# A change to a kernel

A Trainium2 kernel in raw Bass for eight cores. Each change is traced through the code before it is run; then its result is given, and at the end why.

## The inputs

From the reference program:

~~~python
kernel_name = 'mk_sandwich_d1_jaxref_1024_4a10fc'
def setup_inputs(seed: int = 0):
    np.random.seed(seed)
    _w = jnp.asarray
    def _L0_attn_setup():
        import jax, jax.numpy as jnp
        import numpy as np
        B, S, HID = (4, 1024, 1024)
        H, D = (16, 64)
        NEG_INF = -10000000000.0
        def rope_alternate(inputs, position, min_timescale=1.0, max_timescale=10000.0):
            d = inputs.shape[-1]
            half = d // 2
            fraction = 2.0 * jnp.arange(half, dtype=jnp.float32) / d
            timescale = min_timescale * (max_timescale / min_timescale) ** fraction
            sinusoid = position[:, :, None, None] / timescale
            sin, cos = (jnp.sin(sinusoid), jnp.cos(sinusoid))
            first, second = jnp.split(inputs, 2, axis=-1)
            return jnp.concatenate([(first * cos - second * sin).astype(inputs.dtype), (second * cos + first * sin).astype(inputs.dtype)], axis=-1)
        key = jax.random.key(seed)
        k1, k2, k3 = jax.random.split(key, 3)
        x = jax.random.normal(k1, (B, S, HID), dtype=jnp.float32)
        wqkv = jax.random.normal(k2, (HID, 3 * H * D), dtype=jnp.float32) * (1.0 / np.sqrt(HID))
        wo = jax.random.normal(k3, (H * D, HID), dtype=jnp.float32) * (1.0 / np.sqrt(H * D))
        return {'x': x, 'wqkv': wqkv, 'wo': wo}
    _L0_attn_in = _L0_attn_setup()
    def _L0_ffn_setup():
        import jax, jax.numpy as jnp
        import numpy as np
        HIDDEN = 1024
        INNER = 4096
        def _weight_quant(w):
            scale = 1.0 / jnp.clip(jnp.mean(jnp.abs(w)), 1e-05)
            wq = jnp.clip(jnp.round(w * scale), -1.0, 1.0) / scale
            return w + jax.lax.stop_gradient(wq - w)
        def _act_quant(x):
            scale = 127.0 / jnp.clip(jnp.max(jnp.abs(x), axis=-1, keepdims=True), 1e-05)
            xq = jnp.clip(jnp.round(x * scale), -128.0, 127.0) / scale
            return x + jax.lax.stop_gradient(xq - x)
        def _bitlinear(x, w):
            return jnp.einsum('bsi,oi->bso', _act_quant(x), _weight_quant(w))
        key = jax.random.key(seed)
        k0, k1, k2, k3 = jax.random.split(key, 4)
        x = jax.random.normal(k0, (4, 2048, HIDDEN), dtype=jnp.float32)
        w_gate = jax.random.normal(k1, (INNER, HIDDEN), dtype=jnp.float32) / np.sqrt(HIDDEN)
        w_up = jax.random.normal(k2, (INNER, HIDDEN), dtype=jnp.float32) / np.sqrt(HIDDEN)
        w_down = jax.random.normal(k3, (HIDDEN, INNER), dtype=jnp.float32) / np.sqrt(INNER)
        return {'x': x, 'w_gate': w_gate, 'w_up': w_up, 'w_down': w_down}
    _L0_ffn_in = _L0_ffn_setup()
    _d = {
        "L0_attn_x": _L0_attn_in["x"],
        "L0_attn_wqkv": _L0_attn_in["wqkv"],
        "L0_attn_wo": _L0_attn_in["wo"],
        "L0_ffn_w_gate": _L0_ffn_in["w_gate"],
        "L0_ffn_w_up": _L0_ffn_in["w_up"],
        "L0_ffn_w_down": _L0_ffn_in["w_down"],
    }
    _x0 = _d["L0_attn_x"]
    _d["L0_attn_x"] = jax.random.normal(jax.random.fold_in(jax.random.key(seed), 1), (4, 4096, 1024), dtype=_x0.dtype)
    del _x0
    return _d
~~~

## The kernel

This version passes the check below. Parts that the changes do not touch are left out, as marked.

~~~python
import numpy as np
import ml_dtypes
from contextlib import ExitStack
import concourse.bass as bass
import concourse.mybir as mybir
from concourse.bass_utils import run_bass_kernel_spmd
F32 = mybir.dt.float32
BF16 = mybir.dt.bfloat16
FP8 = mybir.dt.float8e4
AF = mybir.ActivationFunctionType
ALU = mybir.AluOpType
AX = mybir.AxisListType.X
B, S, DM, H, DH, INNER = 4, 4096, 1024, 16, 64, 4096
NT = 2048
NKB = S // 128
EPS = 1e-5
MAGIC = 12582912.0
PI = 3.14159274
C1 = 6.28125
C2 = 0.0019353071795864769
# ... lines 21 to 26 stand in the diff
    M_ORDER += chunks[:3] + ([(s_ - 1, None)] if s_ else []) + chunks[3:]
M_ORDER += [(3, None)]
NM = len(M_ORDER)
NG = 40
def rows_at(h, s_):
    return NM * h + M_ORDER.index((s_, None)) + 1
def group(n):
# ... lines 34 to 49 stand in the diff
    x_h = nc.dram_tensor("xp", [S, DM], F32, kind="ExternalInput")
    wk_h = nc.dram_tensor("wk", [DM, DM], F32, kind="ExternalInput")
    wq_h = nc.dram_tensor("wq", [DM, DM], F32, kind="ExternalInput")
    wv_h = nc.dram_tensor("wv", [DM, DM], F32, kind="ExternalInput")
    wo_h = nc.dram_tensor("wo", [DM, DM], F32, kind="ExternalInput")
    wg_h = nc.dram_tensor("wgt", [DM, INNER], F32, kind="ExternalInput")
    wu_h = nc.dram_tensor("wut", [DM, INNER], F32, kind="ExternalInput")
    wd_h = nc.dram_tensor("wdt", [INNER, DM], F32, kind="ExternalInput")
    mask_h = nc.dram_tensor("masks", [128, 512], BF16, kind="ExternalInput")
    pos_h = nc.dram_tensor("pos", [128, 1024], F32, kind="ExternalInput")
    frac_h = nc.dram_tensor("frac", [128, 1], F32, kind="ExternalInput")
    idn_h = nc.dram_tensor("ident", [128, 128], BF16, kind="ExternalInput")
    zero_h = nc.dram_tensor("zeros", [2, NT], BF16, kind="ExternalInput")
    out_h = nc.dram_tensor("out", [NT, DM], F32, kind="ExternalOutput")
# ... lines 64 to 74 stand in the diff
    acc = esP.enter_context(nc.psum_tensor("acc", [128, 512], F32))
    mp = [esP.enter_context(nc.psum_tensor("mp%d" % i, [128, 512], F32))
          for i in range(3)]
    esP.close()
    esP = ExitStack()
    esP.enter_context(nc.psum_tensor("sp_acc", [128, 2560], F32))
    mt = [esP.enter_context(nc.psum_tensor("mt%d" % i, [128, 1024], BF16))
          for i in range(3)]
    esP.close()
    lp = es.enter_context(nc.psum_tensor("lp", [128, 2048], F32))
    cp = es.enter_context(nc.psum_tensor("cp", [128, 1024], F32))
    dp = es.enter_context(nc.psum_tensor("dp", [128, 1024], F32))
    def sbuf(stack, name, shape, dt):
# ... lines 88 to 96 stand in the diff
    cc = sbuf(es, "cc", [128, 2], F32)
    esW = ExitStack()
    wt = sbuf(esW, "wt", [128, 2 * 2048], F32)
    esW.close()
    woS = sbuf(es, "woS", [128, 8 * 1024], BF16)
    esA = ExitStack()
    wkS = sbuf(esA, "wkS", [128, 8 * 1024], BF16)
    wqS = sbuf(esA, "wqS", [128, 8 * 1024], BF16)
    wvS = sbuf(esA, "wvS", [128, 8 * 1024], BF16)
    xin = sbuf(esA, "xin", [128, 4 * 1024], F32)
    xn = sbuf(esA, "xn", [128, 4 * 1024], BF16)
    xnT = sbuf(esA, "xnT", [128, 2 * 4096], BF16)
# ... lines 109 to 126 left out
    wgS = sbuf(es, "wgS", [128, 8 * 4096], FP8)
    wuS = sbuf(es, "wuS", [128, 8 * 4096], FP8)
    wdS = sbuf(es, "wdS", [128, 32 * 1024], FP8)
    w8S = [wgS, wuS, wdS]
# ... lines 131 to 141 stand in the diff
    nm = sbuf(esB, "nm", [128, 4], F32)
    tri = sbuf(esB, "tri", [128, 4 * 66], BF16)
    esB.close()
# ... lines 145 to 169 left out
    esC.close()
    def sem(name):
# ... lines 172 to 183 stand in the diff
    d_wt = [sem("d_wt0"), sem("d_wt1")]
    d_wu = [sem("d_wu0"), sem("d_wu1")]
# ... lines 186 to 191 stand in the diff
    d_wo = sem("d_wo")
    d_ct = [sem("d_ct0"), sem("d_ct1")]
# ... lines 194 to 197 left out
    g_cst = sem("g_cst")
# ... lines 199 to 202 left out
    g_kb = sem("g_kb")
    g_w8 = sem("g_w8")
    g_cn = sem("g_cn")
    g_r1 = sem("g_r1")
    g_r2 = sem("g_r2")
    g_r3 = sem("g_r3")
# ... lines 209 to 214 stand in the diff
    s_silu = sem("s_silu")
    s_qt = sem("s_qt")
    v_mv = sem("v_mv")
    v_xn = sem("v_xn")
    v_kr = sem("v_kr")
    v_qr = sem("v_qr")
    v_rot = sem("v_rot")
    v_wsum = sem("v_wsum")
    v_wsc = sem("v_wsc")
    v_m = sem("v_m")
    v_hl = sem("v_hl")
    v_rl = sem("v_rl")
# ... lines 227 to 236 left out
    v_dr = sem("v_dr")
    v_out = sem("v_out")
# ... lines 239 to 245 stand in the diff
    t_o = sem("t_o")
    t_g = sem("t_g")
    t_u = sem("t_u")
    t_dn = sem("t_dn")
    def weight_src(n):
        wi, r = divmod(n, 16)
        if wi < 2:
            src = w_in[wi].ap()[(r // 2) * 128:(r // 2 + 1) * 128,
                                (r % 2) * 2048:(r % 2 + 1) * 2048]
        else:
            src = w_in[2].ap()[r * 256:(r + 1) * 256, :].rearrange(
                "(a p) f -> p a f", p=128)
        return src, wi, r * 2048
    def wt_half(n):
        if n < 32:
            return wt[:, (n % 2) * 2048:(n % 2 + 1) * 2048]
# ... lines 262 to 282 stand in the diff
            e.wait_ge(v_rot, n + 1)
            if r < 4:
                dst = bass.AP(kt_h, g * 256 * S + c * 512,
                              [[S, 128], [128 * S, 2], [1, 512]])
                src = bass.AP(kst, p * 1024, [[4096, 128], [512, 2], [1, 512]])
            else:
                dst = bass.AP(qt_h, g * 256 * NT + c * 256,
                              [[NT, 128], [128 * NT, 2], [1, 256]])
                src = bass.AP(kst, p * 1024, [[4096, 128], [512, 2], [1, 256]])
            e.dma_start(dst, src).then_inc(d_ks[p], 16)
        for t in range(4):
# ... lines 294 to 309 stand in the diff
            e.wait_ge(d_ks[p], 16 * 2 * NCH)
# ... lines 311 to 317 stand in the diff
            if h >= 3:
                e.wait_ge(t_pv, NG * (h - 2))
            for half in range(2):
                r0 = (2 * g + half) * 128 + j * 32
                e.dma_start(kT[b][half * 32:half * 32 + 32, :],
                            kt_h.ap()[r0:r0 + 32, :]).then_inc(d_k[b], 16)
                e.dma_start(qT[b][half * 32:half * 32 + 32, :],
                            qt_h.ap()[r0:r0 + 32, :]).then_inc(d_k[b], 16)
            e.dma_start(qT[b][64:66, :], zero_h.ap()).then_inc(d_k[b], 16)
        def load_v(p):
# ... lines 328 to 346 stand in the diff
            e.dma_start(rb[:], bass.AP(rl_h, h * NT, [[0, 64], [1, NT]])
                        ).then_inc(d_rb, 16)
        def store_ctx(h):
            e.wait_ge(g_cn, h + 1)
# ... lines 351 to 362 stand in the diff
            sums(h, 1)
            if h > 0:
# ... lines 365 to 370 stand in the diff
                load_v(h // 2 + 2)
        spread(H - 1)
        store_ctx(H - 1)
        e.wait_ge(d_ctx, 16 * H)
# ... lines 375 to 385 left out
        for i in range(-1, 18):
# ... lines 387 to 404 left out
            if 0 <= i < 16:
                if i >= 2:
                    e.wait_ge(t_dn, i - 1)
                for qh in range(4):
                    e.wait_ge(v_hq, 4 * i + qh + 1)
                    e.dma_start_transpose(
                        bass.AP(hqT, (i % 2) * 4096 + qh * 1024,
                                [[8192, 128], [128, 8], [1, 128]]),
                        hq[:, qh * 1024:(qh + 1) * 1024]).then_inc(d_hqT, 16)
        e.wait_ge(d_out[0], 16 * 8)
        e.wait_ge(d_out[1], 16 * 8)
# ... lines 416 to 422 stand in the diff
            e.dma_start(bass.AP(w_s, 0, [[8192, 128], [1024, 8], [1, 1024]]),
                        w.ap().rearrange("(a p) f -> p a f", p=128)
                        ).then_inc(done, 16)
        load_wx(wk_h, wkS, d_wk)
        def rstd(n, mv, o, rs, done):
            e.tensor_scalar(rs[:, o + 1:o + 2], mv[:, o + 1:o + 2], EPS, None,
                            ALU.add).then_inc(g_ve, 1)
            e.wait_ge(g_ve, n + 1)
            e.tensor_tensor(rs[:, o:o + 1], rs[:, o + 1:o + 2], cc[:, 0:1],
                            ALU.pow).then_inc(done, 1)
# ... lines 433 to 439 left out
        for i in range(2):
            a = ang[:, i * 1024:(i + 1) * 1024]
            e.tensor_scalar(a, pos[:], inv[:, 0:1], i * PI / 2, ALU.mult,
                            ALU.add).then_inc(g_an, 1)
            e.wait_ge(g_an, 6 * i + 1)
            e.tensor_scalar(trn[:], a, 0.15915494309189535, MAGIC, ALU.mult,
                            ALU.add).then_inc(g_an, 1)
            e.wait_ge(g_an, 6 * i + 2)
            e.tensor_scalar(tq[:], trn[:], -MAGIC, -C1, ALU.add,
                            ALU.mult).then_inc(g_an, 1)
            e.wait_ge(g_an, 6 * i + 3)
            e.tensor_tensor(a, a, tq[:], ALU.add).then_inc(g_an, 1)
            e.wait_ge(g_an, 6 * i + 4)
            e.tensor_scalar(tq[:], trn[:], -MAGIC, -C2, ALU.add,
                            ALU.mult).then_inc(g_an, 1)
            e.wait_ge(g_an, 6 * i + 5)
            e.tensor_tensor(a, a, tq[:], ALU.add).then_inc(g_an, 1)
# ... lines 457 to 462 left out
        e.wait_ge(t_v, NKB)
        e.wait_ge(s_ve, NKB)
        e.wait_ge(v_rot, 8 * NCH)
        for p in range(4):
# ... lines 467 to 475 stand in the diff
        def load_w(n):
            src = weight_src(n)[0]
# ... lines 478 to 493 stand in the diff
        def divide(h):
# ... lines 495 to 506 stand in the diff
            ternary(3 * h + 1)
            ternary(3 * h + 2)
        e.dma_start(bass.AP(woS, 0, [[8192, 128], [1024, 8], [1, 1024]]),
                    wo_h.ap().rearrange("(p r) f -> r p f", r=128)
                    ).then_inc(d_wo, 16)
        divide(H - 1)
        e.wait_ge(d_ctx, 16 * H)
        for i in range(-1, 18):
# ... lines 515 to 521 left out
            if 0 <= k < 16:
# ... lines 523 to 526 left out
                e.drain()
                e.tensor_tensor(rs3[:, 2:3], rs3[:, 1:2], cc[:, 0:1],
                                ALU.pow)
                e.drain()
                e.tensor_tensor(rs3[:, 0:1], rs3[:, 2:3], sdv[:, o:o + 1],
                                ALU.mult).then_inc(g_r3, 1)
    def program_scalar(e):
        def load_w(n):
            if n >= 2:
                e.wait_ge(s_ws, n - 1)
            e.dma_start(wt_half(n), weight_src(n)[0]).then_inc(d_wt[n % 2], 16)
        def weight_sum(n):
            e.wait_ge(d_wt[n % 2], 16 * (n // 2 + 1))
# ... lines 540 to 547 stand in the diff
            e.dma_start(val_h.ap()[:, t * 1040:(t + 1) * 1040],
                        vst[:, p * 1040:(p + 1) * 1040]).then_inc(d_vs[p], 16)
        def values(t):
            p, j = t % 2, t % 4
            e.wait_ge(t_v, t + 1)
            if t >= 2:
# ... lines 554 to 564 stand in the diff
                         ang[:, i * 1024:(i + 1) * 1024],
# ... lines 566 to 575 left out
        e.wait_ge(g_cst, 1)
# ... lines 577 to 588 stand in the diff
            if h >= 2:
                e.wait_ge(g_cn, h - 1)
            e.activation(st[h % 2][0:65, s_ * 512:(s_ + 1) * 512],
# ... lines 592 to 597 stand in the diff
            e.wait_ge(t_qk, n + 1)
            if n >= 3:
                e.wait_ge(t_pv, n - 2)
            e.activation(
                bass.AP(pt, (n % 3) * 1024 + o,
                        [[3072, 128], [512, 2], [1, 512 - o]]),
                bass.AP(sp, (n % 2) * 1024 + o,
                        [[2048, 128], [512, 2], [1, 512 - o]]),
# ... lines 606 to 611 stand in the diff
            for c in range(8):
# ... lines 613 to 625 left out
    def program_vector(e):
        def stats(t):
# ... lines 628 to 635 left out
            e.drain()
# ... lines 637 to 661 stand in the diff
                e.wait_ge(t_q, 4 * c + j + 1)
# ... lines 663 to 672 stand in the diff
            e.tensor_tensor(a, fs, cs, ALU.mult)
            e.tensor_tensor(b, sf, sn, ALU.mult).then_inc(read, 1)
            if n >= 4:
                e.wait_ge(d_ks[p], 16 * (n // 4))
            e.drain()
# ... lines 678 to 682 left out
            e.drain().then_inc(v_rot, 1)
# ... lines 684 to 686 left out
        for c in range(NCH):
            for r in range(8):
                if c + 1 < NCH and r % 2 == 0:
                    stats(4 * (c + 1) + r // 2)
                if c == 0 and r == 0:
                    e.wait_ge(d_tab, 16 * 32)
# ... lines 693 to 717 stand in the diff
            e.wait_ge(t_m, n + 1)
            if c is None:
                e.tensor_copy(qT[h % 3][64:66, i * 512:(i + 1) * 512],
                              mt[n % 3][64:66, 0:512]).then_inc(v_m, 1)
            else:
                j, s_ = i % 4, i // 4
                w = 512 if i % 2 or c < i // 2 else 256
                if i % 4 == 0 and c == 0:
                    e.drain()
                e.reduce_max(mc[:, j * 8 + c:j * 8 + c + 1],
                             mp[n % 3][:, 0:w], axis=AX).then_inc(v_m, 1)
                if j == 3 and c == i // 2:
                    e.drain()
                    for a in range(2):
                        e.reduce_max(
# ... lines 733 to 735 left out
                            axis=AX, negate=True)
                    e.drain()
                    e.tensor_copy(bass.AP(tri, 64, [[264, 128], [66, 4]]),
                                  nm[:])
                    e.drain()
                    e.tensor_tensor(bass.AP(tri, 65, [[264, 128], [66, 4]]),
# ... lines 742 to 748 stand in the diff
        e.wait_ge(d_ctx, 16 * H)
        def stats_of(src, o, bs, mv, done):
            e.bn_stats(bs[:, 0:6], src[:, o:o + 512])
            e.bn_stats(bs[:, 6:12], src[:, o + 512:o + 1024])
            e.drain()
            e.bn_aggr(mv[:], bs[:]).then_inc(done, 1)
# ... lines 755 to 757 left out
        def front2(j):
# ... lines 759 to 761 left out
            e.tensor_scalar(x1, cp[:], mv1[:, 0:1], rs1[:, 0:1],
                            ALU.subtract, ALU.mult).then_inc(v_or, 1)
            e.wait_ge(d_xr[j % 2], 16 * (j // 2 + 1))
            e.drain()
            e.tensor_add(x1, x1, xr[:, (j % 2) * 1024:(j % 2 + 1) * 1024]
                         ).then_inc(v_x1, 1)
            e.drain()
            stats_of(x1b, o, bs2, mv2, v_mv2)
        def front3(j):
# ... lines 771 to 775 left out
            e.drain()
            e.reduce_max(qs[:, 0:1], zb[:], axis=AX,
                         apply_absolute_value=True)
            e.drain()
            e.tensor_scalar(qs[:, 1:2], qs[:, 0:1], 1e-5, None, ALU.max)
            e.drain()
# ... lines 782 to 784 left out
            e.drain().then_inc(v_sgu, 1)
            e.tensor_scalar(qs[:, 3:4], qs[:, 2:3], 127.0, None, ALU.mult)
            e.drain()
# ... lines 788 to 791 left out
            e.drain()
# ... lines 793 to 797 left out
        def last2(k):
# ... lines 799 to 803 left out
            e.tensor_scalar(ob, dp[:], mv3[:, 0:1], rs3[:, 0:1],
                            ALU.subtract, ALU.mult).then_inc(v_dr, 1)
            e.drain()
            e.tensor_add(ob, ob, x1b[:, (k % 4) * 1024:(k % 4 + 1) * 1024]
                         ).then_inc(v_out, 1)
        def h_chunk(i, c):
# ... lines 810 to 813 left out
            e.scalar_tensor_tensor(
# ... lines 815 to 817 left out
                ALU.mult, ALU.mult).then_inc(v_h, 1)
        def h_max(half):
            e.drain()
# ... lines 821 to 823 left out
        def h_quant(i):
            o = (i % 4) * 2
            e.drain()
            e.tensor_max(hs[:, 2:3], hs[:, 0:1], hs[:, 1:2])
            e.drain()
            e.tensor_scalar(hs[:, 3:4], hs[:, 2:3], 1e-5, None, ALU.max)
            e.drain()
# ... lines 831 to 833 left out
            e.drain()
            e.tensor_scalar(hs[:, 5:6], hs[:, 4:5], 127.0, None,
                            ALU.mult).then_inc(v_hsc, 1)
# ... lines 837 to 840 left out
            for qh in range(4):
                e.wait_ge(s_qt, 4 * i + qh + 1)
                e.tensor_scalar(hq[:, qh * 1024:(qh + 1) * 1024],
                                hbuf[:, qh * 1024:(qh + 1) * 1024],
                                MAGIC, None, ALU.subtract).then_inc(v_hq, 1)
            e.drain()
# ... lines 847 to 871 left out
        for k in (14, 15):
            last1(k)
# ... lines 874 to 930 stand in the diff
            i, c = M_ORDER[r]
            k, q = kT[h % 3], qT[h % 3]
            if n >= 3:
                e.wait_ge(v_m, n - 2)
            if c is None:
                e.wait_ge(v_hl, 4 * h + i + 1)
                for j in range(4):
                    x = e.transpose(mt[n % 3][0:66, j * 128:(j + 1) * 128],
                                    tri[:, j * 66:(j + 1) * 66], idn[:])
                x.then_inc(t_m, 1)
                return
            if r == 0:
# ... lines 943 to 950 stand in the diff
                             start=False, stop=True)
            x.then_inc(t_m, 1)
        def scores(n):
            h, s_, m = group(n)
            k, q = kT[h % 3], qT[h % 3]
            j = max(0, m - 4 * s_)
            if m == 0:
                e.wait_ge(v_m, rows_at(h, s_))
            if n >= 2:
                e.wait_ge(s_exp, n - 1)
            for a in range(2):
# ... lines 962 to 969 stand in the diff
                                 msk[:, a * 128:(a + 1) * 128], start=False,
                                 stop=True)
            x.then_inc(t_qk, 1)
        def context(n):
            h, s_, m = group(n)
            o = max(0, m - 4 * s_) * 128
            if m == 0 and h % 2 == 0 and s_ == 0:
                e.wait_ge(d_v[h // 2 % 2], 16 * (h // 4 + 1))
            if m == 0 and n > 0:
                e.wait_ge(s_ev, 4 * h + s_)
            e.wait_ge(s_exp, n + 1)
            for a in range(2):
# ... lines 982 to 988 stand in the diff
            x.then_inc(t_pv, 1)
# ... lines 990 to 992 left out
        for n in range(NG * H):
            if n + 1 < NG * H:
# ... lines 995 to 1004 left out
        e.wait_ge(s_ev, 4 * H)
# ... lines 1006 to 1017 left out
        def gate_up(ti):
            e.wait_ge(d_xqT, 16 * (ti + 1))
            for c in range(8):
# ... lines 1021 to 1023 left out
                for w, o, done in ((wgS, 0, t_g), (wuS, 1024, t_u)):
# ... lines 1025 to 1031 left out
                    i.then_inc(done, 1)
# ... lines 1033 to 1046 left out
        e.wait_ge(g_w8, NWT)
# ... lines 1048 to 1120 left out
~~~

## The check

Each version is built for the chip and then run in the instruction-level simulator with its race detector on. The run must end, and the outputs must be finite and agree with the reference within bounds. A version can fail by a data race, a semaphore race, a deadlock, NaN or inf, wrong values, a read of memory that it has not written, or a refusal by the build. The simulator fills memory that was never written with NaN and refuses most reads of bytes that still belong to an earlier tile.

## Change 1, to the kernel above

~~~diff
--- before.py
+++ after.py
@@ -21,6 +21,8 @@
 MASKED = -8e10
 NCH = 8
 NWT = 48
+NWA = 24
+NWB = 4 * (NWT - NWA)
 M_ORDER = []
 for s_ in range(4):
     chunks = [(4 * s_ + j, c) for j in range(4) for c in range((4 * s_ + j) // 2 + 1)]
@@ -34,16 +36,21 @@
     h, r = divmod(n, NG)
     s_ = 0 if r < 4 else 1 if r < 12 else 2 if r < 24 else 3
     return h, s_, r - 2 * s_ * (s_ + 1)
+COST = [0.0]
+for r_ in range(NG):
+    s_, m_ = group(r_)[1:]
+    COST.append(COST[-1] + (4.0 if m_ < 4 * s_ else 4.5 - (m_ - 4 * s_)))
 def maxima_at(n):
     h, r = divmod(n, NG)
     if h == 0 and r < 24:
         s_ = group(n)[1]
         a, b, r0, k = rows_at(0, s_), rows_at(0, s_ + 1), 2 * s_ * (s_ + 1), 4 * s_ + 4
-        return a + (b - a) * (r - r0) // k
-    if h == 0:
-        a = rows_at(0, 3)
-        return a + (2 * NM - a) * (r - 24) // 16
-    return min(NM * (h + 1) + NM * r // NG, NM * H)
+    elif h == 0:
+        a, b, r0, k = rows_at(0, 3), 2 * NM, 24, 16
+    else:
+        a, b, r0, k = NM * (h + 1), NM * (h + 2), 0, NG
+    done = (COST[r] - COST[r0]) / (COST[r0 + k] - COST[r0])
+    return min(a + int((b - a) * done), NM * H)
 def build_nc():
     nc = bass.Bass("TRN2", target_bir_lowering=False)
     es = ExitStack()
@@ -64,11 +71,15 @@
     kt_h = nc.dram_tensor("kt", [8 * 128, S], BF16, kind="Internal")
     qt_h = nc.dram_tensor("qt", [8 * 128, NT], BF16, kind="Internal")
     val_h = nc.dram_tensor("v", [128, NKB * 1040], BF16, kind="Internal")
+    ls_h = nc.dram_tensor("ls", [H, NT], F32, kind="Internal")
     rl_h = nc.dram_tensor("rl", [H, NT], F32, kind="Internal")
+    ws_h = nc.dram_tensor("ws", [3, 128], F32, kind="Internal")
     ctx_h = nc.dram_tensor("ctx", [128, 8 * NT], BF16, kind="Internal")
     w_in = [wg_h, wu_h, wd_h]
     esP = ExitStack()
-    pj = esP.enter_context(nc.psum_tensor("pj", [128, 4096], F32))
+    pj = esP.enter_context(nc.psum_tensor("pj", [128, 3072], F32))
+    tp = [esP.enter_context(nc.psum_tensor("tp%d" % i, [128, 1024], BF16))
+          for i in range(2)]
     esP.close()
     esP = ExitStack()
     sp = esP.enter_context(nc.psum_tensor("sp", [128, 2048], F32))
@@ -88,9 +99,10 @@
         return stack.enter_context(nc.sbuf_tensor(name, shape, dt))
     idn = sbuf(es, "idn", [128, 128], BF16)
     msk = sbuf(es, "msk", [128, 512], BF16)
-    onesf = sbuf(es, "onesf", [128, 128], F32)
-    wsum = sbuf(es, "wsum", [128, NWT], F32)
-    wst3 = sbuf(es, "wst3", [128, 4], F32)
+    wsum = sbuf(es, "wsum", [128, NWA + NWB], F32)
+    wpt = sbuf(es, "wpt", [128, 4], F32)
+    wal = sbuf(es, "wal", [128, 3 * 128], F32)
+    wtot = sbuf(es, "wtot", [128, 4], F32)
     wsc = sbuf(es, "wsc", [128, 4], F32)
     wm = sbuf(es, "wm", [128, 4], F32)
     wm127 = sbuf(es, "wm127", [128, 4], F32)
@@ -131,11 +143,12 @@
     esB = ExitStack()
     kT = [sbuf(esB, "kT%d" % i, [128, S], BF16) for i in range(3)]
     qT = [sbuf(esB, "qT%d" % i, [128, NT], BF16) for i in range(3)]
-    vP = [sbuf(esB, "vP%d" % i, [128, NKB * 130], BF16) for i in range(2)]
+    vP = [sbuf(esB, "vP%d" % i, [128, NKB * 130 + 64], BF16) for i in range(2)]
     pt = sbuf(esB, "pt", [128, 3 * 1024], BF16)
     st = [sbuf(esB, "st%d" % i, [128, NT], F32) for i in range(2)]
-    lg = sbuf(esB, "lg", [128, 512], F32)
-    rg = sbuf(esB, "rg", [128, 512], F32)
+    lg = sbuf(esB, "lg", [128, 2 * 16], F32)
+    rg = sbuf(esB, "rg", [128, 2 * 16], F32)
+    wb = sbuf(esB, "wb", [128, 2 * 512], F32)
     rb = sbuf(esB, "rb", [64, NT], F32)
     cn = sbuf(esB, "cn", [64, NT], BF16)
     mc = sbuf(esB, "mc", [128, 32], F32)
@@ -172,12 +185,12 @@
         return es.enter_context(nc.semaphore(name))
     d_frac = sem("d_frac")
     d_pos = sem("d_pos")
-    d_cst = sem("d_cst")
+    d_idn = sem("d_idn")
+    d_msk = sem("d_msk")
     d_wk = sem("d_wk")
     d_wq = sem("d_wq")
     d_wv = sem("d_wv")
     d_x = [sem("d_x%d" % i) for i in range(4)]
-    d_xt = [sem("d_xt0"), sem("d_xt1")]
     d_tab = sem("d_tab")
     d_ks = [sem("d_ks%d" % i) for i in range(4)]
     d_vs = [sem("d_vs0"), sem("d_vs1")]
@@ -186,6 +199,10 @@
     d_k = [sem("d_k%d" % i) for i in range(3)]
     d_v = [sem("d_v0"), sem("d_v1")]
     d_l = [sem("d_l0"), sem("d_l1")]
+    d_lg = [sem("d_lg0"), sem("d_lg1")]
+    d_wb = [sem("d_wb0"), sem("d_wb1")]
+    d_wp = sem("d_wp")
+    d_wa = sem("d_wa")
     d_rl = sem("d_rl")
     d_rb = sem("d_rb")
     d_ctx = sem("d_ctx")
@@ -209,6 +226,8 @@
     s_inv = sem("s_inv")
     s_tab = sem("s_tab")
     s_ws = sem("s_ws")
+    s_wb = sem("s_wb")
+    s_xt = sem("s_xt")
     s_ve = sem("s_ve")
     s_exp = sem("s_exp")
     s_ev = sem("s_ev")
@@ -239,7 +258,7 @@
     t_k = sem("t_k")
     t_q = sem("t_q")
     t_v = sem("t_v")
-    t_ws = sem("t_ws")
+    t_tp = sem("t_tp")
     t_m = sem("t_m")
     t_qk = sem("t_qk")
     t_pv = sem("t_pv")
@@ -262,21 +281,13 @@
         return bass.AP(wt, (n % 2) * 2048, [[4096, 128], [1024, 2], [1, 1024]])
     def program_sync(e):
         e.dma_start(frac[:], frac_h.ap()).then_inc(d_frac, 16)
+        e.dma_start(idn[:], idn_h.ap()).then_inc(d_idn, 16)
         def load_x(t):
             if t >= 4:
                 e.wait_ge(v_xn, t - 3)
             e.dma_start(xin[:, (t % 4) * 1024:(t % 4 + 1) * 1024],
                         x_h.ap()[t * 128:(t + 1) * 128, :]
                         ).then_inc(d_x[t % 4], 16)
-        def turn(t):
-            c, j = divmod(t, 4)
-            e.wait_ge(v_xn, t + 1)
-            if c >= 2:
-                e.wait_ge(t_v, 4 * (c - 1))
-            e.dma_start_transpose(
-                bass.AP(xnT, (c % 2) * 4096 + j * 128,
-                        [[8192, 128], [512, 8], [1, 128]]),
-                xn[:, j * 1024:(j + 1) * 1024]).then_inc(d_xt[c % 2], 16)
         def store_rot(n):
             c, r = divmod(n, 8)
             g, p = r % 4, n % 4
@@ -294,16 +305,13 @@
             load_x(t)
         e.dma_start(pos[:], pos_h.ap()).then_inc(d_pos, 16)
         for t in range(4):
-            turn(t)
             load_x(t + 4)
-        e.dma_start(idn[:], idn_h.ap()).then_inc(d_cst, 16)
-        e.dma_start(msk[:], mask_h.ap()).then_inc(d_cst, 16)
+        e.dma_start(msk[:], mask_h.ap()).then_inc(d_msk, 16)
         for c in range(NCH):
             for r in range(8):
                 store_rot(8 * c + r)
                 if r % 2 == 0 and c + 1 < NCH:
                     t = 4 * (c + 1) + r // 2
-                    turn(t)
                     if t + 4 < NKB:
                         load_x(t + 4)
         for p in range(4):
@@ -311,7 +319,7 @@
         e.wait_ge(d_vs[0], 16 * 2 * NCH)
         e.wait_ge(d_vs[1], 16 * 2 * NCH)
         e.wait_ge(t_v, NKB)
-        e.wait_ge(s_ws, NWT)
+        e.wait_ge(s_ws, NWA)
         def load_kq(h):
             g, j = divmod(h, 4)
             b = h % 3
@@ -328,19 +336,34 @@
             if p >= 2:
                 e.wait_ge(t_pv, 2 * NG * (p - 1))
             e.dma_start(
-                bass.AP(vP[p % 2], 0, [[NKB * 130, 128], [130, NKB], [1, 130]]),
+                bass.AP(vP[p % 2], 0, [[NKB * 130 + 64, 128], [130, NKB], [1, 130]]),
                 bass.AP(val_h, p * 130, [[NKB * 1040, 128], [1040, NKB], [1, 130]])
             ).then_inc(d_v[p % 2], 16)
         def sums(h, s_):
             e.wait_ge(s_ev, 4 * h + s_ + 1)
-            e.dma_start(lg[32 * (h % 2) + s_:32 * (h % 2) + s_ + 1, :],
+            e.dma_start(ls_h.ap()[h:h + 1, s_ * 512:(s_ + 1) * 512],
                         st[h % 2][64:65, s_ * 512:(s_ + 1) * 512]
                         ).then_inc(d_l[h % 2], 16)
+        def load_sums(h):
+            p = h % 2
+            e.wait_ge(d_l[p], 64 * (h // 2 + 1))
+            if h >= 2:
+                e.wait_ge(v_rl, h - 1)
+            e.dma_start(lg[:, p * 16:(p + 1) * 16],
+                        bass.AP(ls_h, h * NT, [[16, 128], [1, 16]])
+                        ).then_inc(d_lg[p], 16)
+        def scale_sums(n):
+            e.wait_ge(v_wsum, n + 1)
+            e.dma_start(bass.AP(ws_h, 0, [[1, 128], [128, 3]]), wpt[:, 0:3]
+                        ).then_inc(d_wp, 16)
+            e.wait_ge(d_wp, 16 * (n + 1))
+            e.dma_start(wal[:], bass.AP(ws_h, 0, [[0, 128], [1, 384]])
+                        ).then_inc(d_wa, 16)
         def spread(h):
             e.wait_ge(v_rl, h + 1)
-            r0 = 32 * (h % 2)
-            e.dma_start(bass.AP(rl_h, h * NT, [[512, 4], [1, 512]]),
-                        rg[r0:r0 + 4, :]).then_inc(d_rl, 16)
+            e.dma_start(bass.AP(rl_h, h * NT, [[16, 128], [1, 16]]),
+                        rg[:, (h % 2) * 16:(h % 2) * 16 + 16]
+                        ).then_inc(d_rl, 16)
             e.wait_ge(d_rl, 16 * (h + 1))
             if h > 0:
                 e.wait_ge(g_cn, h)
@@ -351,12 +374,16 @@
             e.dma_start(ctx_h.ap()[(h % 2) * 64:(h % 2) * 64 + 64,
                                    (h // 2) * NT:(h // 2 + 1) * NT],
                         cn[:]).then_inc(d_ctx, 16)
+        e.wait_ge(g_kb, 1)
         load_kq(0)
         load_kq(1)
         load_v(0)
+        scale_sums(0)
         load_kq(2)
         load_v(1)
         for h in range(H):
+            if h == 4:
+                scale_sums(1)
             sums(h, 0)
             if h > 0:
                 spread(h - 1)
@@ -365,6 +392,7 @@
                 store_ctx(h - 1)
             sums(h, 2)
             sums(h, 3)
+            load_sums(h)
             if h + 3 < H:
                 load_kq(h + 3)
             if h % 2 == 1 and h // 2 + 2 < 8:
@@ -416,7 +444,6 @@
     def program_gpsimd(e):
         e.memset(cc[:, 0:1], -0.5)
         e.memset(cc[:, 1:2], MAGIC)
-        e.memset(onesf[:], 1.0)
         e.memset(bass.AP(vst, 64, [[2080, 128], [65, 32], [1, 1]]), 1.0)
         e.drain().then_inc(g_cst, 1)
         def load_wx(w, w_s, done):
@@ -467,9 +494,14 @@
             e.wait_ge(d_ks[p], 16 * 2 * NCH)
         e.wait_ge(d_vs[0], 16 * 2 * NCH)
         e.wait_ge(d_vs[1], 16 * 2 * NCH)
-        e.wait_ge(s_ws, NWT)
+        e.wait_ge(s_ws, NWA)
         for b in range(3):
-            e.memset(kT[b][64:66, :], 1.0)
+            e.memset(kT[b][64:128, :], 1.0)
+            e.drain()
+            e.memset(qT[b][64:128, :], 0.0)
+            e.drain()
+        for b in range(2):
+            e.memset(vP[b][:, NKB * 130:NKB * 130 + 64], 0.0)
             e.drain()
         e.memset(tri[:], 0.0)
         e.drain().then_inc(g_kb, 1)
@@ -478,16 +510,24 @@
             e.dma_start(wt_half(n), src).then_inc(d_wu[n % 2], 16)
         def ternary(n):
             src, wi, o = weight_src(n)
-            w = wt[:, (n % 2) * 2048:(n % 2 + 1) * 2048]
             e.wait_ge(d_wu[n % 2], 16 * (n // 2 + 1))
-            e.tensor_scalar(w, w, wsc[:, wi:wi + 1], MAGIC, ALU.mult, ALU.add)
-            e.drain()
-            e.tensor_scalar(w, w, MAGIC + 1.0, MAGIC - 1.0, ALU.min, ALU.max)
-            e.drain()
-            e.tensor_scalar(w, w, -MAGIC, 1.0, ALU.add, ALU.mult)
-            e.drain()
-            e.tensor_copy(w8S[wi][:, o:o + 2048], w,
-                          saturate=False).then_inc(g_w8, 1)
+            w = [wt[:, i:i + 512] for i in range((n % 2) * 2048,
+                                                 (n % 2) * 2048 + 2048, 512)]
+            for i in range(4):
+                e.tensor_scalar(w[i], w[i], wsc[:, wi:wi + 1], MAGIC,
+                                ALU.mult, ALU.add)
+            e.drain()
+            for i in range(4):
+                e.tensor_scalar(w[i], w[i], MAGIC + 1.0, MAGIC - 1.0, ALU.min,
+                                ALU.max)
+            e.drain()
+            for i in range(4):
+                e.tensor_scalar(w[i], w[i], -MAGIC, 1.0, ALU.add, ALU.mult)
+            e.drain()
+            for i in range(4):
+                x = e.tensor_copy(w8S[wi][:, o + i * 512:o + (i + 1) * 512],
+                                  w[i], saturate=False)
+            x.then_inc(g_w8, 1)
             e.drain()
             if n + 2 < NWT:
                 load_w(n + 2)
@@ -495,12 +535,17 @@
             e.wait_ge(d_rb, 16 * (h + 1))
             if h > 0:
                 e.wait_ge(d_ctx, 16 * h)
-            e.tensor_tensor(cn[:], st[h % 2][0:64, :], rb[:],
-                            ALU.mult).then_inc(g_cn, 1)
+            for i in range(0, NT, 512):
+                x = e.tensor_tensor(cn[:, i:i + 512], st[h % 2][0:64, i:i + 512],
+                                    rb[:, i:i + 512], ALU.mult)
+            x.then_inc(g_cn, 1)
+            e.drain()
         e.wait_ge(v_wsc, 1)
         load_w(0)
         load_w(1)
         for h in range(H):
+            if h == 5:
+                e.wait_ge(v_wsc, 2)
             ternary(3 * h)
             if h > 0:
                 divide(h - 1)
@@ -540,8 +585,18 @@
             e.drain()
             e.activation(wab[:], wt[:, (n % 2) * 2048:(n % 2 + 1) * 2048],
                          AF.Abs, accum_out=wsum[:, n:n + 1]).then_inc(s_ws, 1)
-            if n + 2 < NWT:
+            if n + 2 < NWA:
                 load_w(n + 2)
+        def turned(t):
+            c, j = divmod(t, 4)
+            e.wait_ge(t_tp, t + 1)
+            if c >= 2:
+                e.wait_ge(t_v, 4 * (c - 1))
+            e.activation(
+                bass.AP(xnT, (c % 2) * 4096 + j * 128,
+                        [[8192, 128], [512, 8], [1, 128]]),
+                bass.AP(tp[t % 2], 0, [[1024, 128], [128, 8], [1, 128]]),
+                AF.Copy).then_inc(s_xt, 1)
         def store_v(t):
             p = t % 2
             e.wait_ge(s_ve, t + 1)
@@ -554,11 +609,14 @@
                 e.wait_ge(d_vs[p], 16 * (t // 2))
             e.activation(
                 bass.AP(vst, p * 1040, [[2080, 128], [65, 16], [1, 64]]),
-                bass.AP(pj, j * 1024, [[4096, 128], [64, 16], [1, 64]]),
+                bass.AP(pj, (2 + j) % 3 * 1024,
+                        [[3072, 128], [64, 16], [1, 64]]),
                 AF.Copy).then_inc(s_ve, 1)
         e.wait_ge(d_frac, 16)
         e.activation(inv[:], frac[:], AF.Exp,
                      scale=-9.210340371976184).then_inc(s_inv, 1)
+        for t in range(4):
+            turned(t)
         for i in range(2):
             e.wait_ge(g_red, i + 1)
             e.activation(tab[:, i * 1024:(i + 1) * 1024],
@@ -577,12 +635,16 @@
         load_w(0)
         load_w(1)
         for c in range(NCH):
-            for n in range(6 * c, 6 * c + 6):
-                weight_sum(n)
+            for j in range(3):
+                weight_sum(3 * c + j)
+                if c + 1 < NCH:
+                    turned(4 * c + 4 + j)
             for t in range(4 * c, 4 * c + 4):
                 values(t)
                 if t > 0:
                     store_v(t - 1)
+                if t == 4 * c and c + 1 < NCH:
+                    turned(4 * c + 7)
         store_v(NKB - 1)
         def evacuate(h, s_):
             e.wait_ge(t_pv, NG * h + 2 * (s_ + 1) * (s_ + 2))
@@ -592,6 +654,24 @@
                          acc[0:65, :], AF.Copy).then_inc(s_ev, 1)
         e.wait_ge(d_vs[0], 16 * 2 * NCH)
         e.wait_ge(d_vs[1], 16 * 2 * NCH)
+        def load_wb(x):
+            n, q = NWA + x // 4, x % 4
+            src = weight_src(n)[0]
+            src = src[:, q * 512:(q + 1) * 512] if n < 32 else \
+                src[:, q // 2, q % 2 * 512:q % 2 * 512 + 512]
+            e.dma_start(wb[:, x % 2 * 512:x % 2 * 512 + 512], src
+                        ).then_inc(d_wb[x % 2], 16)
+        def piece_sum(x):
+            if x > 0:
+                e.wait_ge(s_wb, x)
+            if x + 1 < NWB:
+                load_wb(x + 1)
+            e.wait_ge(d_wb[x % 2], 16 * (x // 2 + 1))
+            w = wb[:, x % 2 * 512:x % 2 * 512 + 512]
+            e.activation(w, w, AF.Abs, accum_out=wsum[:, NWA + x:NWA + x + 1]
+                         ).then_inc(s_wb, 1)
+        e.wait_ge(g_kb, 1)
+        load_wb(0)
         for n in range(NG * H):
             h, s_, m = group(n)
             o = max(0, m - 4 * s_) * 128
@@ -606,6 +686,8 @@
                 AF.Exp, scale=0.125).then_inc(s_exp, 1)
             if m == 0 and n > 0:
                 evacuate(h if s_ else h - 1, (s_ - 1) % 4)
+            if n % 2 == 1 and n // 2 < NWB:
+                piece_sum(n // 2)
         evacuate(H - 1, 3)
         for i in range(16):
             e.wait_ge(v_sgu, i + 1)
@@ -637,25 +719,25 @@
             e.bn_aggr(mva[:, p * 2:p * 2 + 2],
                       bsa[:, p * 12:p * 12 + 12]).then_inc(v_mv, 1)
         def normalise(t):
-            p, c = t % 2, t // 4
+            p = t % 2
             x = (t % 4) * 1024
             e.wait_ge(g_rs, t + 1)
-            if c >= 1:
-                e.wait_ge(d_xt[(c - 1) % 2], 64 * ((c - 1) // 2 + 1))
+            if t >= 4:
+                e.wait_ge(t_tp, t - 3)
             e.tensor_scalar(xn[:, x:x + 1024], xin[:, x:x + 1024],
                             mva[:, p * 2:p * 2 + 1], rsa[:, p * 2:p * 2 + 1],
                             ALU.subtract, ALU.mult).then_inc(v_xn, 1)
         def rotate(c, r):
             n, p = 8 * c + r, r % 4
             j = r % 4
+            b = r % 3 * 1024
             if r < 4:
                 e.wait_ge(t_k, 4 * c + j + 1)
                 w, read = 512, v_kr
                 cs = bass.AP(cosT, c * 512, [[S, 128], [0, 2], [1, 512]])
                 sn = bass.AP(sinT, c * 512, [[S, 128], [0, 2], [1, 512]])
-                fs = bass.AP(pj, j * 1024, [[4096, 128], [512, 2], [1, 512]])
-                sf = bass.AP(pj, j * 1024 + 512,
-                             [[4096, 128], [-512, 2], [1, 512]])
+                fs = bass.AP(pj, b, [[3072, 128], [512, 2], [1, 512]])
+                sf = bass.AP(pj, b + 512, [[3072, 128], [-512, 2], [1, 512]])
                 a = bass.AP(t1, 0, [[1024, 128], [512, 2], [1, 512]])
                 b = bass.AP(t2, 0, [[1024, 128], [512, 2], [1, 512]])
             else:
@@ -663,10 +745,10 @@
                 w, read = 256, v_qr
                 cs = bass.AP(cosT, c * 512, [[S, 128], [0, 2], [256, 2], [1, 128]])
                 sn = bass.AP(sinT, c * 512, [[S, 128], [0, 2], [256, 2], [1, 128]])
-                fs = bass.AP(pj, j * 1024,
-                             [[4096, 128], [512, 2], [128, 2], [1, 128]])
-                sf = bass.AP(pj, j * 1024 + 512,
-                             [[4096, 128], [-512, 2], [128, 2], [1, 128]])
+                fs = bass.AP(pj, b,
+                             [[3072, 128], [512, 2], [128, 2], [1, 128]])
+                sf = bass.AP(pj, b + 512,
+                             [[3072, 128], [-512, 2], [128, 2], [1, 128]])
                 a = bass.AP(t1, 0, [[1024, 128], [512, 2], [128, 2], [1, 128]])
                 b = bass.AP(t2, 0, [[1024, 128], [512, 2], [128, 2], [1, 128]])
             e.drain()
@@ -693,25 +775,33 @@
                 rotate(c, r)
                 if c + 1 < NCH and r % 2 == 0:
                     normalise(4 * (c + 1) + r // 2)
-        e.wait_ge(s_ws, NWT)
-        e.reduce_sum(wst3[:, 0:3],
-                     bass.AP(wsum, 0, [[NWT, 128], [16, 3], [1, 16]]),
-                     axis=AX)
-        e.memset(wst3[:, 3:4], 0.0)
-        e.drain().then_inc(v_wsum, 1)
-        e.wait_ge(t_ws, 1)
-        e.tensor_scalar(wm[:], pj[:, 0:4], 1.0 / (INNER * DM), 1e-5, ALU.mult,
-                        ALU.max)
-        e.drain()
-        e.reciprocal(wsc[:], wm[:]).then_inc(v_wsc, 1)
-        e.tensor_scalar(wm127[:], wm[:], 1.0 / 127.0, None, ALU.mult)
+        def weight_scales(n):
+            e.wait_ge(d_wa, 16 * (n + 1))
+            e.reduce_sum(wtot[:, 0:3],
+                         bass.AP(wal, 0, [[384, 128], [128, 3], [1, 128]]),
+                         axis=AX)
+            e.drain()
+            e.tensor_scalar(wm[:, 0:3], wtot[:, 0:3], 1.0 / (INNER * DM),
+                            1e-5, ALU.mult, ALU.max)
+            e.drain()
+            e.reciprocal(wsc[:, 0:3], wm[:, 0:3])
+            e.tensor_scalar(wm127[:, 0:3], wm[:, 0:3], 1.0 / 127.0, None,
+                            ALU.mult)
+            e.drain().then_inc(v_wsc, 1)
+        def partition_sums(cols):
+            for i, (a, b) in enumerate(cols):
+                e.reduce_sum(wpt[:, i:i + 1], wsum[:, a:b], axis=AX)
+            e.drain().then_inc(v_wsum, 1)
+        e.wait_ge(s_ws, NWA)
+        partition_sums(((0, 16), (16, 24), (16, 24)))
         e.wait_ge(g_kb, 1)
         def reciprocals(h):
-            r0 = 32 * (h % 2)
-            e.wait_ge(d_l[h % 2], 64 * (h // 2 + 1))
+            p = h % 2
+            e.wait_ge(d_lg[p], 16 * (h // 2 + 1))
             if h >= 2:
                 e.wait_ge(d_rl, 16 * (h - 1))
-            e.reciprocal(rg[r0:r0 + 4, :], lg[r0:r0 + 4, :]).then_inc(v_rl, 1)
+            e.reciprocal(rg[:, p * 16:(p + 1) * 16],
+                         lg[:, p * 16:(p + 1) * 16]).then_inc(v_rl, 1)
         for n in range(NM * H):
             h, r = divmod(n, NM)
             i, c = M_ORDER[r]
@@ -742,7 +832,14 @@
                                     nm[:],
                                     bass.AP(tri, 64, [[264, 128], [66, 4]]),
                                     ALU.subtract).then_inc(v_hl, 1)
-            if h >= 2 and r == 12:
+            if n == NM:
+                weight_scales(0)
+            if h == 5 and r == 40:
+                e.wait_ge(s_wb, NWB)
+                partition_sums(((0, 16), (16, 56), (56, 120)))
+            if h == 5 and r == 70:
+                weight_scales(1)
+            if h >= 2 and r == 24:
                 reciprocals(h - 2)
         reciprocals(H - 2)
         reciprocals(H - 1)
@@ -874,57 +971,91 @@
             last2(k)
     def program_tensor(e):
         e.wait_ge(d_wk, 16)
+        def turn(t):
+            e.wait_ge(v_xn, t + 1)
+            if t >= 2:
+                e.wait_ge(s_xt, t - 1)
+            for k in range(8):
+                o = (t % 4) * 1024 + k * 128
+                i = e.transpose(tp[t % 2][:, k * 128:(k + 1) * 128],
+                                xn[:, o:o + 128], idn[:])
+            i.then_inc(t_tp, 1)
         def project(w, rhs, o, col, width):
             for k in range(8):
                 i = e.matmul(pj[:, o:o + width],
                              w[:, k * 1024 + col:k * 1024 + col + 128],
                              rhs(k), start=(k == 0), stop=(k == 7))
             return i
+        e.wait_ge(d_idn, 16)
+        for t in range(4):
+            turn(t)
+        e.wait_ge(d_wk, 16)
         for c in range(NCH):
             x0 = (c % 2) * 4096
-            e.wait_ge(d_xt[c % 2], 64 * (c // 2 + 1))
+            e.wait_ge(s_xt, 4 * (c + 1))
             def all_tokens(k):
                 return xnT[:, x0 + k * 512:x0 + (k + 1) * 512]
             def own_tokens(k):
                 return bass.AP(xnT, x0 + k * 512,
                                [[8192, 128], [256, 2], [1, 128]])
-            for g in range(4):
-                if c > 0:
-                    e.wait_ge(s_ve, 4 * (c - 1) + g + 1)
+            def keys(g):
+                if g < 3 and c > 0:
+                    e.wait_ge(s_ve, 4 * (c - 1) + g + 2)
+                elif g == 3:
+                    e.wait_ge(v_kr, 4 * c + 1)
                 for half in range(2):
-                    i = project(wkS, all_tokens, g * 1024 + half * 512,
+                    i = project(wkS, all_tokens, g % 3 * 1024 + half * 512,
                                 g * 256 + half * 128, 512)
                 i.then_inc(t_k, 1)
-            if c == 0:
-                e.wait_ge(d_wq, 16)
-            for g in range(4):
-                e.wait_ge(v_kr, 4 * c + g + 1)
+            def queries(g):
+                if g < 3:
+                    e.wait_ge(v_kr, 4 * c + g + 2)
+                else:
+                    e.wait_ge(v_qr, 4 * c + 1)
                 for half in range(2):
-                    i = project(wqS, own_tokens, g * 1024 + half * 512,
+                    i = project(wqS, own_tokens,
+                                (4 + g) % 3 * 1024 + half * 512,
                                 g * 256 + half * 128, 256)
                 i.then_inc(t_q, 1)
-            if c == 0:
-                e.wait_ge(d_wv, 16)
-            for j in range(4):
-                e.wait_ge(v_qr, 4 * c + j + 1)
+            def values(j):
+                if j < 3:
+                    e.wait_ge(v_qr, 4 * c + j + 2)
+                else:
+                    e.wait_ge(s_ve, 4 * c + 1)
                 for half in range(2):
+                    o = (8 + j) % 3 * 1024 + half * 512
                     for k in range(8):
                         i = e.matmul(
-                            pj[:, j * 1024 + half * 512:
-                               j * 1024 + (half + 1) * 512],
+                            pj[:, o:o + 512],
                             xnT[:, x0 + k * 512 + j * 128:
                                 x0 + k * 512 + (j + 1) * 128],
                             wvS[:, k * 1024 + half * 512:
                                 k * 1024 + (half + 1) * 512],
                             start=(k == 0), stop=(k == 7))
                 i.then_inc(t_v, 1)
-        e.wait_ge(v_wsum, 1)
-        e.wait_ge(g_cst, 1)
+            def turn_next(j):
+                if c + 1 < NCH:
+                    turn(4 * (c + 1) + j)
+            for g in range(3):
+                keys(g)
+            turn_next(0)
+            keys(3)
+            if c == 0:
+                e.wait_ge(d_wq, 16)
+            queries(0)
+            turn_next(1)
+            queries(1)
+            queries(2)
+            turn_next(2)
+            queries(3)
+            if c == 0:
+                e.wait_ge(d_wv, 16)
+            values(0)
+            turn_next(3)
+            for j in range(1, 4):
+                values(j)
         e.wait_ge(s_ve, NKB)
-        e.matmul(pj[:, 0:4], onesf[:], wst3[:], start=True,
-                 stop=True).then_inc(t_ws, 1)
-        e.wait_ge(v_wsc, 1)
-        e.wait_ge(d_cst, 32)
+        e.wait_ge(d_msk, 16)
         e.wait_ge(g_kb, 1)
         def maxima(n):
             h, r = divmod(n, NM)
@@ -943,8 +1074,8 @@
                 e.wait_ge(d_k[h % 3], 80 * (h // 3 + 1))
             last = c == i // 2
             w = 512 if i % 2 or not last else 256
-            x = e.matmul(mp[n % 3][:, 0:w], q[0:66, i * 128:(i + 1) * 128],
-                         k[0:66, c * 512:c * 512 + w], start=True,
+            x = e.matmul(mp[n % 3][:, 0:w], q[:, i * 128:(i + 1) * 128],
+                         k[:, c * 512:c * 512 + w], start=True,
                          stop=not last)
             if last:
                 x = e.matmul(mp[n % 3][:, w - 256:w], idn[:], msk[:, 256:512],
@@ -962,8 +1093,8 @@
                 kb = 2 * m + a
                 o = (n % 2) * 1024 + a * 512
                 x = e.matmul(sp[:, o + j * 128:o + 512],
-                             k[0:66, kb * 128:(kb + 1) * 128],
-                             q[0:66, s_ * 512 + j * 128:(s_ + 1) * 512],
+                             k[:, kb * 128:(kb + 1) * 128],
+                             q[:, s_ * 512 + j * 128:(s_ + 1) * 512],
                              start=True, stop=m < 4 * s_)
                 if m >= 4 * s_:
                     x = e.matmul(sp[:, o + j * 128:o + (j + 1) * 128], idn[:],
@@ -982,7 +1113,7 @@
                 kb = 2 * m + a
                 po = (n % 3) * 1024 + a * 512
                 vo = kb * 130 + (h % 2) * 65
-                x = e.matmul(acc[0:65, o:512], vP[h // 2 % 2][:, vo:vo + 65],
+                x = e.matmul(acc[:, o:512], vP[h // 2 % 2][:, vo:vo + 128],
                              pt[:, po + o:po + 512],
                              start=(m == 0 and a == 0),
                              stop=(m == 4 * s_ + 3 and a == 1))
~~~

### Trace

1. Diff, in order.
 - Constants: NWA=24, NWB=96; `COST` and `maxima_at` repace the maxima rows on the tensor queue.
 - DRAM `ls`, `ws`; PSUM `pj` shrinks to 3072 columns (6 banks), with `tp0`, `tp1` bf16 (1 bank each).
 - SBUF: `onesf`, `wst3` go; `wpt`, `wal`, `wtot`, `wb` come; `lg`, `rg` become [128,32]; `vP` gains 64 columns.
 - Semaphores: `d_idn`, `d_msk`, `d_lg`, `d_wb`, `d_wp`, `d_wa`, `s_wb`, `s_xt`, `t_tp`; `d_xt`, `d_cst`, `t_ws` go.
 - Sync: DMA transposes removed; `load_sums`, `scale_sums` added, the second at h == 4.
 - GpSimd: wider memsets, `ternary` and `divide` in pieces, `v_wsc` 2 awaited at h == 5.
 - Scalar: `turned`, 24 weight sums, then 96 `piece_sum` calls among the exps.
 - Vector: `pj` regions by r % 3; `weight_scales` and the second `partition_sums` inside the maxima loop; reciprocals move to r == 24.
 - Tensor: transposes, three-region projections, 128-row operands.

2. Do three `pj` regions collide? Rotation r uses region r % 3; keys g % 3, queries (4+g) % 3, values (8+j) % 3. keys(0) of chunk c reuses the region of values(1): it waits `s_ve` 4(c-1)+2, which is that read. keys(3) waits `v_kr` 4c+1 for keys(0). queries(0), region 1, waits `v_kr` 4c+2. queries(3) waits `v_qr` 4c+1 for queries(0). values(0), region 2, waits `v_qr` 4c+2 for queries(1); values(3) waits `s_ve` 4c+1. All match. In `rotate`, `fs` and `sf` take the integer `b` before `b` becomes the t2 pattern.

3. Does the transpose ring deadlock? turn(4c+4) needs normalise(4c+4), which follows rotate(c,0), needing only keys(0). turn(4c+5) needs rotate(c,2); turn(4c+6) needs rotate(c,4), thus queries(0); turn(4c+7) needs rotate(c,6), thus queries(2). Each producer stands earlier on the tensor queue. Scalar runs turned(4c+4..4c+6), values(4c), turned(4c+7); the tensor queue issues turn(4c+6) before values(0) and turn(4c+7) after it. `xn` slots wait `t_tp` t-3; `xnT` waits `t_v` 4(c-1) of its chunk. The ring closes for first, middle and last chunks.

4. New operands. `kT` rows 64:128 are ones and `qT` rows 64:128 zeros before `g_kb`, and sync waits `g_kb` before loading, so the 128-row products add nothing from rows 66 up. `vP`: largest vo = 31*130+65 = 4095, plus 128 is 4223, inside 4224; the pad is zeroed. The transposes write bf16 from bf16, which the Trainium skill's PSUM page allows. `piece_sum(x)` waits `s_wb` x before loading into the slot of piece x-1.

5. Column sums: gate is columns 0..15. Up is columns 16..23 plus pieces of n = 24..31, columns 24..55: (16,56). Down is (56,120). The first, incomplete scales for up and down are not used: n = 16 is ternary(3*5+1), after `v_wsc` 2.

6. When does the second sum run? Vector, after handling row h == 5, r == 40:
 `e.wait_ge(s_wb, NWB)`, which is 96.
 Scalar produces these by `if n % 2 == 1 and n // 2 < NWB: piece_sum(n // 2)`. Piece 95 is at n = 191, head 4, group 31, after an exp that waits `t_qk` 192. So scores(191) must have been issued on the tensor queue.

7. What must the tensor queue issue before scores(191)? NM: the chunks are 6+14+22+30 = 72, with four None rows, so 76. For head h ≥ 1, `maxima_at` runs from 76(h+1) to 76(h+2): head 5's rows, 380 to 455, are issued during head 4's groups, not head 5's. COST: 12 for s=0, 28, 44, 60; total 144. COST[24] = 84, COST[25] = 88, COST[31] = 112. At group 25: int(76*88/144) = 46, so the count is 426. At group 31: int(76*112/144) = 59, so 439.

8. How far can the tensor queue go while vector waits? Vector has finished rows 0 to 420, and each row increments `v_m` once, so `v_m` = 421. `maxima(n)` opens with `e.wait_ge(v_m, n - 2)`: row 423 needs 421 and passes; row 424 needs 422 and blocks. Row 424 falls under a count of 425 or more, reached at group 25, n = 185. Group 31 comes six groups later on the same in-order queue.

9. Can the left-out lines of the main loop (995 to 1004) save it? They hold the call to `maxima_at`, so whether its argument is n or n+1 is not visible. A shift of one or two groups changes nothing: at COST[29] = 104 the count is 380+54 = 434, still past 424. Only a lag of about six groups would let scores(191) out first.

10. Does scalar reach 96 otherwise? With scores stopped near n = 184 to 186, pieces stop near 91 to 93, so `s_wb` is about 92 to 94. No other line increments it. The cycle is: vector waits `s_wb` 96, scalar needs `t_qk` 192 for piece 95, tensor waits `v_m` 422, and vector owes that increment. Sync also stands at h == 4 in `scale_sums(1)`, waiting `v_wsum` 2 behind the same vector line.

11. Is anything met earlier? `scale_sums(0)` needs `v_wsum` 1, given before vector's `g_kb` wait; `weight_scales(0)` at row 76 then finds `d_wa` 16. reciprocals(0) at h == 2, r == 24 runs during head 1 and needs evacuate(0,3), done at scalar n = 40. reciprocals(3) needs load_sums(3), after evacuate(3,3) at n = 160; its row 404 is issued near group 14 of head 4, after that. These close.

12. A later weakness: `weight_scales(1)` rewrites `wsc[:, 0:3]`, while `ternary` up to n = 14 reads `wsc[:, 0:1]` on GpSimd. The chain through `g_cn` 3 proves only that ternary(9) has run, so nothing printed orders ternary(10..14) with the write. It lies behind the stuck wait.

13. Weighing: the wait at row 420 is reached on every schedule, and the counts miss by six groups. The `wsc` race comes after it and is only possible. The forecast is a hang in head 4, with the unseen loop lines the remaining doubt.

Verdict before the run: it deadlocks (chance of passing: 9 in 100).

### Result

The version was refused by the build.

~~~text
ValueError: Your last dimension for ws ap.ap=[[1, 128], [128, 3]] isn't contiguous! This results in O(n) DMAs for 1 element each. Fix or silence with `dma_start(..., allow_slow_non_contiguous=True)` or `with nc.allow_non_contiguous_dma(reason=...)`, which add [1, 1] padding
  line 1187, in build_nc: @block.sync
  line 1189, in _: program_sync(sync)
  line 381, in program_sync: scale_sums(0)
  line 357, in scale_sums: e.dma_start(bass.AP(ws_h, 0, [[1, 128], [128, 3]]), wpt[:, 0:3]
~~~

## Trying a fix

The message names the `ws` pattern `[[1, 128], [128, 3]]` of `scale_sums`, which the change added: its last dimension steps 128, so each of the 384 floats is a separate run. The DRAM side has to be partition-major, `[[3, 128], [1, 3]]`; the flat load of 384 into `wal` stays contiguous, and the reduction takes step 3. The other printed new DMA patterns end in step 1. Steps 6 to 10 found a second fault behind this one: the wait for `s_wb` 96 after row 420 stops the tensor queue at row 424, while piece 95 needs group 31 with a count of 439. After row 446, `v_m` is 447 and rows up to 449 may issue, so r == 66 suffices and still precedes r == 70. Step 12 found that `wsc` column 0 is rewritten unordered with `ternary`. That column is already final, so call 1 needs to write only columns 1 and 2.

~~~diff
--- before.py
+++ after.py
@@ -355,5 +355,5 @@
         def scale_sums(n):
             e.wait_ge(v_wsum, n + 1)
-            e.dma_start(bass.AP(ws_h, 0, [[1, 128], [128, 3]]), wpt[:, 0:3]
+            e.dma_start(bass.AP(ws_h, 0, [[3, 128], [1, 3]]), wpt[:, 0:3]
                         ).then_inc(d_wp, 16)
             e.wait_ge(d_wp, 16 * (n + 1))
@@ -779,5 +779,5 @@
             e.wait_ge(d_wa, 16 * (n + 1))
             e.reduce_sum(wtot[:, 0:3],
-                         bass.AP(wal, 0, [[384, 128], [128, 3], [1, 128]]),
+                         bass.AP(wal, 0, [[384, 128], [1, 3], [3, 128]]),
                          axis=AX)
             e.drain()
@@ -785,5 +785,5 @@
                             1e-5, ALU.mult, ALU.max)
             e.drain()
-            e.reciprocal(wsc[:, 0:3], wm[:, 0:3])
+            e.reciprocal(wsc[:, n:3], wm[:, n:3])
             e.tensor_scalar(wm127[:, 0:3], wm[:, 0:3], 1.0 / 127.0, None,
                             ALU.mult)
@@ -835,5 +835,5 @@
             if n == NM:
                 weight_scales(0)
-            if h == 5 and r == 40:
+            if h == 5 and r == 66:
                 e.wait_ge(s_wb, NWB)
                 partition_sums(((0, 16), (16, 56), (56, 120)))
~~~

Both sides of the store now end in a unit step, and the reduction gathers the same 128 values per matrix. Row 446 lets the tensor queue pass group 31 by several groups, even if the unseen call looks one or two groups ahead. Sync resumes before head 5 needs `g_cn` 4. Column 0 of `wsc` is written once. The remaining risk is a fault in the left-out lines or in the many other new orderings. Chance of passing: 72 in 100.

The patched version passed the check.

The pass confirms the new `ws` store and its strided sum; the patched version was not run on a chip. For the check the store is cured, with no check switched off. No run tested r == 66 or the `wsc` slice alone, so the hang rests on the counts and on the left-out lines that call `maxima_at`, and the race on the printed waits. Moving the sum shortens the gap before `weight_scales(1)` from 30 rows to 4.

## Why change 1 failed

The rule, as the message puts it for this raw Bass DMA: the last dimension has to be contiguous unless the caller opts in by an argument or a context. The Trainium skill's DMA page gives the reason, one descriptor per element for a strided last dimension.

Before the change there was no such store: the partition sums went through a matmul with `onesf` and never left the core. The transposition now falls to VectorE's strided read of `wal`.

On a chip. The build refuses this version, so no program exists and nothing reaches a chip.

The trace in hindsight. No step examined the address pattern of the new `ws` store. Step 1 listed `scale_sums`, step 4 ("New operands") checked only the matmuls, `vP`, the transposes and the `piece_sum` slots, and step 11 passed `scale_sums(0)` on its semaphores alone: "`weight_scales(0)` at row 76 then finds `d_wa` 16". The build stopped there, before any queue could wait.

Step 13's hang is second in order and was not run. Its counts hold: row 420 leaves `v_m` at 421, row 424 needs 422, group 25 asks for 426 rows. In the patched version row 446 leaves `v_m` at 447, so rows up to 449 may issue, beyond the 439 of group 31, and that cycle is open.

Step 12's `wsc` overlap, not run either, is gone in the patched version: the second pass writes columns 1 and 2 only, through `wsc[:, n:3]`. The rewrites of column 0 in `wm` and `wm127` stay and store the same values, since the gate sum is already complete.

To carry over. When a change adds a DMA in raw Bass, read the last [step, count] pair on both sides before tracing any semaphores: a step above 1 with a count above 1 is refused by this builder unless the caller opts in by an argument or a context.
